# A change to a kernel

A Trainium2 kernel in raw Bass. Each change is traced through the code before it is run; then its result is given, and at the end why.

## The inputs

From the reference program:

~~~python
kernel_name = 'mk_gnn_resnorm_d1_gnn_r32_d19efb'
_drawn_inputs = setup_inputs
def setup_inputs(seed: int=0):
    np.random.seed(seed)
    _w = jnp.asarray
    def _rec_inputs():
        import jax
        import jax.numpy as jnp
        _gk = jax.random.key(seed)
        x = -0.0003713 + 1 * jax.random.normal(jax.random.fold_in(_gk, 1), (50000, 128), jnp.float32)
        src = jax.random.randint(jax.random.fold_in(_gk, 2), (50000,), 0, 50000, jnp.int32)
        dst = jax.random.randint(jax.random.fold_in(_gk, 3), (50000,), 0, 50000, jnp.int32)
        _o = jnp.argsort(dst, stable=True)
        src = src[_o]
        dst = dst[_o]
        edge_weight = jax.random.uniform(jax.random.fold_in(_gk, 12), (50000,), jnp.float32, 0.0, 1)
        return (x, src, dst, edge_weight)
    x, src, dst, edge_weight = _rec_inputs()
    def _L0_gnn_setup():
        import jax, jax.numpy as jnp
        import numpy as np
        N = 3125
        E = 25000
        D = 128
        key = jax.random.key(seed)
        ks = jax.random.split(key, 12)
        s = lambda fan_in: 1.0 / np.sqrt(fan_in)
        return {'h': jax.random.normal(ks[0], (N, D), dtype=jnp.float32), 'w': jax.random.uniform(ks[1], (E,), dtype=jnp.float32), 'src': jax.random.randint(ks[2], (E,), 0, N, dtype=jnp.int32), 'dst': jax.random.randint(ks[3], (E,), 0, N, dtype=jnp.int32), 'W1': jax.random.uniform(ks[4], (2 * D + 1, D), jnp.float32, -s(2 * D + 1), s(2 * D + 1)), 'b1': jnp.zeros((D,), jnp.float32), 'W2': jax.random.uniform(ks[5], (D, D), jnp.float32, -s(D), s(D)), 'b2': jnp.zeros((D,), jnp.float32), 'U1': jax.random.uniform(ks[6], (2 * D, D), jnp.float32, -s(2 * D), s(2 * D)), 'c1': jnp.zeros((D,), jnp.float32), 'U2': jax.random.uniform(ks[7], (D, D), jnp.float32, -s(D), s(D)), 'c2': jnp.zeros((D,), jnp.float32)}
    _L0_gnn_all = _L0_gnn_setup()
    _L0_gnn_in = {k: v for k, v in _L0_gnn_all.items() if k in ('W1', 'b1', 'W2', 'b2', 'U1', 'c1', 'U2', 'c2')}
    del _L0_gnn_all
    return {'x': x, 'src': src, 'dst': dst, 'edge_weight': edge_weight, 'L0_gnn_W1': _L0_gnn_in['W1'], 'L0_gnn_b1': _L0_gnn_in['b1'], 'L0_gnn_W2': _L0_gnn_in['W2'], 'L0_gnn_b2': _L0_gnn_in['b2'], 'L0_gnn_U1': _L0_gnn_in['U1'], 'L0_gnn_c1': _L0_gnn_in['c1'], 'L0_gnn_U2': _L0_gnn_in['U2'], 'L0_gnn_c2': _L0_gnn_in['c2']}
def setup_inputs(seed=0):
    import zlib
    import numpy as np
    out = dict(_drawn_inputs(seed))
    spreads = {'L0_gnn_b1': (0.0, 0.8),
     'L0_gnn_b2': (0.0, 0.573),
     'L0_gnn_c1': (0.0, 0.1),
     'L0_gnn_c2': (0.0, 0.1)}
    factors = {'edge_weight': 64.0}
    for name, (base, spread) in spreads.items():
        noise = np.random.default_rng([zlib.crc32(name.encode()), seed]).standard_normal(out[name].shape)
        drawn = base * np.exp(spread * noise) if base else spread * noise
        out[name] = jnp.asarray(drawn.astype(out[name].dtype))
    for name, factor in factors.items():
        out[name] = (out[name] * factor).astype(out[name].dtype)
    return out
~~~

## The kernel

This version passes the check below. Parts that the changes do not touch are left out, as marked.

~~~python
# ... lines 1 to 7 stand in the diff
    N, D = x.shape
    E = src.shape[0]
    P = 128
    Q = 4
    CH = P * Q
    NC = -(-E // CH)
    assert N == E and D == P and NC % 2 == 0 and NC <= P
    EP = NC * CH
    TAIL = E - (NC - 1) * CH
    TAILP = TAIL // Q
    assert TAIL % Q == 0 and EP > N
    PAD_NODE = EP - 1
    RESTART = -3.0e38
    EPS = 1e-5
    GR = CH // 2
    WIN = 3 * P
    LAST_WIN = N - WIN
    LAST_EWIN = EP - WIN
    DE = D + 4
    NONE = -1.0e6
    NT = -(-N // P)
    PAIRS = 8
    SLOTS = 4
    w_rows = nc.dram_tensor("w_rows", (NC, 9, CH), BF16, kind="Internal").ap()
    restart_rows = nc.dram_tensor("restart_rows", (NC, CH), BF16, kind="Internal").ap()
    place_rows = nc.dram_tensor("place_rows", (NC, CH), F16, kind="Internal").ap()
    dst_rows = nc.dram_tensor("dst_rows", (NC, CH), F32, kind="Internal").ap()
    msg_rows = nc.dram_tensor("msg_rows", (EP, DE), F32, kind="Internal").ap()
    with ExitStack() as ctx:
        def sb(name, shape, dt):
            return ctx.enter_context(nc.sbuf_tensor(name, shape, dt))
        def ps(name):
            return ctx.enter_context(nc.psum_tensor(name, [P, CH], F32))
        def sem(name):
            return ctx.enter_context(nc.semaphore(name))
        ident = sb("ident", [P, P], F32)
        ones = sb("ones", [P, P], F32)
        ones_b = sb("ones_b", [3, P], BF16)
        count_i = sb("count_i", [P, CH], I32)
# ... lines 47 to 56 left out
        b1_col, b2_col, c1_col = sb("b1_col", [P, 1], F32), sb("b2_col", [P, 1], F32), sb("c1_col", [P, 1], F32)
        w1c_f = sb("w1c_f", [3, 2, D], F32)
        w1c_part = sb("w1c_part", [3, 3, D], BF16)
        w1c12 = sb("w1c12", [12, D], BF16)
# ... lines 61 to 68 stand in the diff
        restart_b = sb("restart_b", [NC, CH], BF16)
        place_h = sb("place_h", [NC, CH], F16)
        ends_f = sb("ends_f", [NC, 3, CH], F32)
        src_idx = sb("src_idx", [P, NC, Q], I32)
        end_node = sb("end_node", [P, NC, Q], F32)
        bound_i, bound = sb("bound_i", [NC, 3], I32), sb("bound", [NC, 3], F32)
        last_sq, last_row = sb("last_sq", [NC, NC], F32), sb("last_row", [NC, NC], F32)
        below, found = sb("below", [NC, 3, CH], F32), sb("found", [NC, 3, CH], F32)
        far_i = found[:, 0, :].bitcast(I32)
# ... lines 78 to 84 stand in the diff
        w12 = sb("w12", [12, SLOTS, CH], BF16)
        restart, place = sb("restart", [P, SLOTS, CH], BF16), sb("place", [P, SLOTS, CH], F16)
        window = sb("window", [P, SLOTS, 2, 3, D], F32)
        window_hi, window_lo = sb("window_hi", [P, 2, 2, 3, D], F32R), sb("window_lo", [P, 2, 2, 3, D], F32R)
# ... lines 89 to 91 left out
        bases = sb("bases", [1, 4 * NC], I32)
        win_row_i = sb("win_row_i", [P, 3], I32)
        win_row = sb("win_row", [P, 3], F32)
# ... lines 95 to 98 left out
        any_misfit = sb("any_misfit", [1, 1], I32)
        tile_src, tile_dst = sb("tile_src", [P, 1], I32), sb("tile_dst", [P, 1], I32)
        tile_dst_row, tile_w = sb("tile_dst_row", [P, P], I32), sb("tile_w", [1, P], F32)
# ... lines 102 to 114 left out
        src_ps, hi_ps, hid_ps, msg_ps = ps("src_ps"), ps("hi_ps"), ps("hid_ps"), ps("msg_ps")
        row_ps, lo_ps, small_ps = ps("row_ps"), ps("lo_ps"), ps("small_ps")
        s_const, s_fill, s_lists, s_weights, s_small = (sem(n) for n in ("s_const", "s_fill", "s_lists", "s_weights", "s_small"))
        s_dve = sem("s_dve")
        s_split, s_moved = sem("s_split"), sem("s_moved")
        s_lists_f = sem("s_lists_f")
        s_src_in = [sem(f"s_src_in{k}") for k in range(SLOTS)]
        s_w_in, s_restart_in = [sem(f"s_w_in{k}") for k in range(SLOTS)], [sem(f"s_restart_in{k}") for k in range(SLOTS)]
        s_place_in = [sem(f"s_place_in{k}") for k in range(SLOTS)]
# ... lines 124 to 130 stand in the diff
        s_hid_hi = sem("s_hid_hi")
        s_t_column = sem("s_t_column")
        s_normal, s_enode, s_recip = sem("s_normal"), sem("s_enode"), sem("s_recip")
        s_ehi, s_elo, s_epick, s_epicked = (sem(n) for n in ("s_ehi", "s_elo", "s_epick", "s_epicked"))
        s_ewindow_in, s_x_in = [sem(f"s_ewindow_in{k}") for k in range(SLOTS)], [sem(f"s_x_in{k}") for k in range(SLOTS)]
        s_out = [sem(f"s_out{k}") for k in range(2)]
# ... lines 137 to 146 stand in the diff
        s_t_dve, s_t_max, s_t_max_turned, s_t_rows, s_t_merged = (
            sem(n) for n in ("s_t_dve", "s_t_max", "s_t_max_turned", "s_t_rows", "s_t_merged"))
        s_n_loaded, s_n_agg, s_n_turned, s_n_columns, s_n_upd_mm, s_n_upd, s_n_y_mm, s_n_var, s_n_std, s_n_ready, s_n_out, s_n_dve = (
            sem(n) for n in ("s_n_loaded", "s_n_agg", "s_n_turned", "s_n_columns", "s_n_upd_mm", "s_n_upd", "s_n_y_mm", "s_n_var",
                             "s_n_std", "s_n_ready", "s_n_out", "s_n_dve"))
        t_src_rows, t_dst_rows, t_held = src_rows[:, 0, 0, :], src_rows[:, 0, 1, :], ewindow[:, 0, 0, 0, :]
# ... lines 153 to 156 left out
        def pipeline(eng, stages, tail=P):
            depth = max(lag for lag, _ in stages)
            head = SLOTS * (-(-(depth + SLOTS) // SLOTS))
            rest = head + (NC - SLOTS - head) // SLOTS * SLOTS
            def turn(t, turn_slot):
                for lag, step in stages:
                    c = t - lag
                    if isinstance(t, int) and not 0 <= c < NC:
                        continue
                    step(c, (turn_slot - lag) % SLOTS, tail if isinstance(c, int) and c == NC - 1 else P)
            for t in range(head):
                turn(t, t % SLOTS)
            with eng.Fori(head, rest - SLOTS + 1, SLOTS) as t:
                for k in range(SLOTS):
                    turn(t + k, k)
            for t in range(rest, NC + depth):
                turn(t, t % SLOTS)
# ... lines 174 to 184 left out
            eng.end_ifs()
        def later(c, lag):
            return not isinstance(c, int) or c >= lag
        def landed(c, slot, slots, per=1):
# ... lines 189 to 200 stand in the diff
            pool.memset(eps[:, :], EPS)
            pool.memset(w12[:, :, :], 1.0)
            pool.iota(count_i[:, :], pattern=[[1, CH]], base=0, channel_multiplier=0)
            pool.iota(bound_i[:, :], pattern=[[GR, 3]], base=0, channel_multiplier=CH)
            pool.iota(node_base_i[:, :], pattern=[[CH, NC]], base=0, channel_multiplier=0)
            pool.memset(max_rows[:, :, :, :], 0.0)
            pool.iota(win_row_i[:, :], pattern=[[P, 3]], base=0, channel_multiplier=1).then_inc(s_fill, 1)
# ... lines 208 to 231 stand in the diff
                        pool.nop(nofuse=True)
                        pool.wait_ge(s_epicked, c - 1)
                    pool.nop(nofuse=True)
                    pool.tensor_tensor(window_lo[:, slot % 2, :, :, :], ewindow[:, slot, :, :, 0:D],
# ... lines 236 to 241 stand in the diff
                    pool.nop(nofuse=True)
                    for rows, idx, table in ((t_src_rows, tile_src, x), (t_dst_rows, tile_dst, x), (t_held, tile_dst, msg_rows)):
                        pool.indirect_dma_start(out=rows, out_offset=None, in_=table[:, :],
                                                in_offset=bass.IndirectOffsetOnAxis(ap=idx[:, 0:1].bitcast(U32), axis=0)).then_inc(s_t_gathered, 16)
                    pool.wait_ge(s_t_rows, t + 1)
                    pool.nop(nofuse=True)
                    pool.indirect_dma_start(out=msg_rows[:, :], out_offset=bass.IndirectOffsetOnAxis(ap=tile_dst[:, 0:1].bitcast(U32), axis=0),
                                            in_=t_rows, in_offset=None).then_inc(s_t_merged, 16)
                tiles(pool, merge_edges)
# ... lines 251 to 277 stand in the diff
            sp.dma_start(place_rows, place_h[:, :]).then_inc(s_place_stored, 16)
            sp.dma_start(restart_rows, restart_b[:, :]).then_inc(s_place_stored, 16)
            sp.wait_ge(s_place_stored, 16 * 2)
            sp.wait_ge(s_base, 1)
            def windowed():
                def load(c, slot, parts):
                    if later(c, SLOTS):
                        sp.wait_ge(s_lo, c - SLOTS + 1)
                    for g in range(2):
                        first = sp.value_load(bases[0:1, bass.ds(c + g * NC, 1)], min_val=0, max_val=LAST_WIN)
                        sp.dma_start(window[:, slot, g, :, :], x[bass.ds(first, WIN), :].rearrange("(k p) f -> p k f", p=P)).then_inc(s_window_in[slot], 16)
                    sp.dma_start(place[:, slot, :], place_rows[bass.ds(c, 1), :].to_broadcast([P, CH])).then_inc(s_place_in[slot], 16)
                def load_weights(c, slot, parts):
                    if not later(c, 1):
                        sp.wait_ge(s_fill, 1)
                    if not later(c, 1):
                        sp.wait_ge(s_w_stored, 16 * 3)
                    if later(c, SLOTS):
                        sp.wait_ge(s_hid_mm, c - SLOTS + 1)
                    sp.dma_start(w12[0:9, slot, :], w_rows[bass.ds(c, 1), :, :].rearrange("a r j -> (a r) j")).then_inc(s_w_in[slot], 16)
                def load_restarts(c, slot, parts):
                    if later(c, SLOTS):
                        sp.wait_ge(s_max, c - SLOTS + 1)
                    sp.dma_start(restart[:, slot, :], restart_rows[bass.ds(c, 1), :].to_broadcast([P, CH])).then_inc(s_restart_in[slot], 16)
# ... lines 302 to 304 left out
                sp.wait_ge(s_ebase, 1)
                def load_messages(c, slot, parts):
# ... lines 307 to 309 left out
                    for g in range(2):
                        first = sp.value_load(bases[0:1, bass.ds(c + (2 + g) * NC, 1)], min_val=0, max_val=LAST_EWIN)
                        sp.dma_start(ewindow[:, slot, g, :, :], msg_rows[bass.ds(first, WIN), :].rearrange("(k p) f -> p k f", p=P)).then_inc(s_ewindow_in[slot], 16)
                def load_x(c, slot, parts):
                    if later(c, SLOTS):
                        sp.wait_ge(s_sum, c - SLOTS + 1)
                    sp.dma_start(x_rows[0:parts, slot, :, :].rearrange("p q f -> p (q f)"),
                                 x[bass.ds(c * CH, parts * Q), :].rearrange("(p q) f -> p (q f)", q=Q)).then_inc(s_x_in[slot], 16)
                def store_out(c, slot, parts):
                    sp.wait_ge(s_normal, c + 1)
                    sp.wait_ge(s_out_ready, c + 1)
                    sp.dma_start(out[bass.ds(c * CH, parts * Q), :].rearrange("(p q) f -> p (q f)", q=Q),
                                 out_rows[0:parts, slot % 2, :, :].rearrange("p q f -> p (q f)")).then_inc(s_out[slot % 2], 16)
                pipeline(sp, [(0, load_messages), (0, load_x), (8, store_out)], tail=TAILP)
                for two in range(2):
# ... lines 325 to 331 stand in the diff
                                 max_rows[:, 0, :, :].rearrange("p q f -> p (q f)")).then_inc(s_cleared, 16)
                sp.dma_start(w1c_row[:, :], W1[2 * D:2 * D + 1, :]).then_inc(s_cleared, 16)
                sp.wait_ge(s_cleared, 16 * (NC + 1))
                def load_edges(t, first):
                    if later(t, 1):
                        sp.wait_ge(s_t_merged, 16 * t)
                    sp.dma_start(tile_src[:, :], src[bass.ds(first, P)].rearrange("(p a) -> p a", a=1)).then_inc(s_t_loaded, 16)
                    sp.dma_start(tile_dst[:, :], dst[bass.ds(first, P)].rearrange("(p a) -> p a", a=1)).then_inc(s_t_loaded, 16)
                    sp.dma_start(tile_dst_row[:, :], dst[bass.ds(first, P)].rearrange("(a p) -> a p", a=1).to_broadcast([P, P])).then_inc(s_t_loaded, 16)
                    sp.dma_start(tile_w[:, :], edge_weight[bass.ds(first, P)].rearrange("(a p) -> a p", a=1)).then_inc(s_t_loaded, 16)
                tiles(sp, load_edges)
                sp.wait_ge(s_t_merged, 16 * NT)
                def nodes(t, first):
                    if later(t, 1):
                        sp.wait_ge(s_n_out, 16 * t)
                    sp.dma_start(t_src_rows, x[bass.ds(first, P), :]).then_inc(s_n_loaded, 16)
                    sp.dma_start(t_held, msg_rows[bass.ds(first, P), :]).then_inc(s_n_loaded, 16)
                    sp.wait_ge(s_n_ready, t + 1)
                    sp.dma_start(out[bass.ds(first, P), :], out_rows[:, 0, 0, :]).then_inc(s_n_out, 16)
# ... lines 351 to 354 left out
        def _(act):
            act.dma_start(bias_f[:, 0, 0:D], c2.rearrange("(a f) -> a f", a=1).to_broadcast([3, D])).then_inc(s_small, 16)
            act.dma_start(bias_f[:, 0, D:2 * D], b1.rearrange("(a f) -> a f", a=1).to_broadcast([3, D])).then_inc(s_small, 16)
            act.dma_start(w1c_f[:, 0, :], W1[2 * D:2 * D + 1, :].to_broadcast([3, D])).then_inc(s_small, 16)
            for tile, part in ((w1a, W1[0:D, :]), (w1b, W1[D:2 * D, :]), (w2, W2[:, :]),
                               (u1a, U1[0:D, :]), (u1b, U1[D:2 * D, :]), (u2, U2[:, :])):
                act.dma_start(tile[:, :], part).then_inc(s_weights, 16)
# ... lines 362 to 375 stand in the diff
                    act.wait_ge(s_window_in[slot], landed(c, slot, SLOTS, 2))
                    if later(c, 2):
                        act.wait_ge(s_picked, c - 1)
                    act.activation(window_hi[:, slot % 2, :, :, :].rearrange("p g k f -> p (g k f)"),
                                   window[:, slot, :, :, :].rearrange("p g k f -> p (g k f)"), ACT.Copy).then_inc(s_hi, 1)
                def src_columns(c, slot, parts):
                    act.wait_ge(s_turned, c + 1)
                    if later(c, 2):
                        act.wait_ge(s_hid_mm, c - 1)
                    act.activation(src_hi[:, slot % 2, :], src_ps[:, :], ACT.Copy).then_inc(s_src_T, 1)
                def dst_columns(c, slot, parts):
# ... lines 387 to 389 left out
                    act.activation(dst_hi[:, slot % 2, :], hi_ps[:, :], ACT.Copy)
                    act.activation(dst_lo[:, slot % 2, :], lo_ps[:, :], ACT.Copy).then_inc(s_dst_T, 1)
# ... lines 392 to 401 left out
                def message_rows(c, slot, parts):
                    act.wait_ge(s_max_turned, c + 1)
                    if later(c, 2):
                        act.wait_ge(s_rows_out[slot % 2], landed(c - 2, slot, 2))
# ... lines 406 to 438 left out
                def normalise(c, slot, parts):
# ... lines 440 to 443 left out
                    for q in range(Q - 1):
                        last = act.activation(out_rows[0:parts, two, q, :], sum_rows[0:parts, slot, q, :], ACT.Identity,
                                              bias=shift[0:parts, slot, q:q + 1], scale=rstd[0:parts, slot, q:q + 1])
                    last.then_inc(s_normal, 1)
                pipeline(act, [(0, split_ewindow), (6, normalise), (1, x_columns), (4, deviation), (2, update_hidden), (1, agg_columns)], tail=TAILP)
            def general():
                def edge_columns(t, first):
                    act.wait_ge(s_t_turned, t + 1)
                    act.activation(t_a_T, src_ps[:, 0:P], ACT.Copy)
                    act.activation(t_b_T, hi_ps[:, 0:P], ACT.Copy).then_inc(s_t_columns, 1)
# ... lines 454 to 458 left out
                def node_columns(t, first):
                    act.wait_ge(s_n_turned, t + 1)
                    act.activation(t_a_T, src_ps[:, 0:P], ACT.Copy)
                    act.activation(t_b_T, hi_ps[:, 0:P], ACT.Copy).then_inc(s_n_columns, 1)
# ... lines 463 to 469 left out
        def _(dve):
            steps = [0]
            def own(ins):
                steps[0] += 1
                ins.then_inc(s_dve, 1)
                dve.wait_ge(s_dve, steps[0])
            def split(part, value, rest):
                own(dve.tensor_copy(part(0), value))
                own(dve.tensor_tensor(rest, value, part(0), ALU.subtract))
# ... lines 479 to 488 stand in the diff
            for g in range(2):
                last = dve.tensor_scalar(place_h[:, g * GR:(g + 1) * GR], dst_f[:, g * GR:(g + 1) * GR],
                                         win_base_f[:, g:g + 1], None, ALU.subtract)
            own(last)
            dve.tensor_tensor(ends_f[:, 0, :], dst_i[:, :], prev_i[:, :], ALU.is_lt)
            dve.tensor_scalar(ends_f[:, 2, :], place_h[:, :], float(WIN - 1), None, ALU.is_gt)
            own(dve.tensor_tensor(ends_f[:, 1, :], far_i, dst_i[:, :], ALU.subtract))
            own(dve.tensor_scalar(ends_f[:, 1, :], ends_f[:, 1, :], float(GR), None, ALU.is_lt))
            dve.tensor_reduce(misfits[:, 0:1], ends_f[:, :, :].rearrange("c k j -> c (k j)"), AX.X, ALU.add).then_inc(s_misfits, 1)
            own(dve.tensor_tensor(restart_f[:, :], dst_i[:, :], prev_i[:, :], ALU.not_equal))
            dve.tensor_scalar(restart_b[:, :], restart_f[:, :], RESTART, None, ALU.mult).then_inc(s_restart, 1)
            dve.wait_ge(s_const, 1)
            dve.tensor_copy(bound[:, :], bound_i[:, :])
            dve.tensor_scalar(last_sq[:, :], ones[0:NC, 0:NC], dst_f[:, CH - 1:CH], None, ALU.mult).then_inc(s_last, 1)
            dve.wait_ge(s_misfit_sum, 1)
# ... lines 504 to 511 stand in the diff
                last = dve.tensor_scalar(below[:, k, 0:NC], last_row[:, :], bound[:, k:k + 1], None, ALU.is_lt)
            own(last)
# ... lines 514 to 539 stand in the diff
                    if later(c, 2):
                        dve.wait_ge(s_hid_mm, c - 1)
                    dve.tensor_tensor(src_lo[:, slot % 2, :], src_ps[:, :], src_hi[:, slot % 2, :].bitcast(F32), ALU.subtract).then_inc(s_src_lo, 1)
                def hidden_rest(c, slot, parts):
                    dve.wait_ge(s_hid_hi, c + 1)
                    if later(c, 2):
# ... lines 546 to 555 stand in the diff
                    if later(c, 2):
                        dve.wait_ge(s_picked, c - 1)
                    for k in range(3):
                        last = dve.tensor_scalar(pick[:, two, k, :], place[:, slot, :], win_row[:, k:k + 1], None, ALU.is_equal)
                    last.then_inc(s_pick, 1)
# ... lines 561 to 564 left out
                def run_maximum(c, slot, parts):
                    two = slot % 2
                    dve.wait_ge(s_msg, c + 1)
                    dve.wait_ge(s_restart_in[slot], landed(c, slot, SLOTS))
# ... lines 569 to 572 left out
                    dve.tensor_tensor_scan(
                        max_T[:, two, :], restart[:, slot, :], msg_T[:, two, :],
                        max_T[:, 1 - two, CH - 1:CH] if later(c, 1) else RESTART, ALU.add, ALU.max).then_inc(s_max, 1)
                def node_column(c, slot, parts):
# ... lines 577 to 583 stand in the diff
                own(last)
                own(dve.tensor_reduce(in_row[:, :], below[:, :, :], AX.X, ALU.add))
                own(dve.scalar_tensor_tensor(out=start[:, :], in0=row_f[:, :], scalar=float(CH), in1=in_row[:, :],
                                             op0=ALU.mult, op1=ALU.add))
                dve.tensor_scalar(ewin_base_f[:, :], start[:, 0:2], float(LAST_EWIN), None, ALU.min).then_inc(s_start, 1)
                dve.wait_ge(s_ebase_T, 1)
                dve.tensor_copy(bases[:, 2 * NC:4 * NC], small_ps[0:1, 0:2 * NC]).then_inc(s_ebase, 1)
                def end_nodes(c, slot, parts):
                    dve.wait_ge(s_ewindow_in[slot], landed(c, slot, SLOTS, 2))
                    if later(c, 2):
                        dve.wait_ge(s_epick, c - 1)
                    dve.tensor_scalar(ewin_node[:, slot % 2, :, :], ewindow[:, slot, :, :, D], node_base[:, bass.ds(c, 1)], None,
                                      ALU.subtract).then_inc(s_enode, 1)
                def pick_ends(c, slot, parts):
# ... lines 598 to 601 left out
                    for g in range(2):
                        for k in range(3):
                            last = dve.tensor_scalar(pick[:, two, k, g * GR:(g + 1) * GR], count[:, g * GR:(g + 1) * GR],
                                                     ewin_node[:, two, g, k:k + 1], None, ALU.is_equal)
                    last.then_inc(s_epick, 1)
                def residual(c, slot, parts):
# ... lines 608 to 611 left out
                    dve.tensor_tensor(sum_rows[0:parts, slot, :, :], x_rows[0:parts, slot, :, :],
                                      (msg_ps, row_ps)[slot % 2][0:parts, :].rearrange("p (q f) -> p q f", q=Q), ALU.add).then_inc(s_sum, 1)
                def statistics(c, slot, parts):
                    dve.wait_ge(s_sum, c + 1)
                    for q in range(Q):
                        last = dve.bn_stats(stats[0:parts, slot, q, :], sum_rows[0:parts, slot, q, :])
                    last.then_inc(s_moments, 1)
                def moments(c, slot, parts):
                    dve.wait_ge(s_moments, c + 1)
                    dve.nop(nofuse=True)
                    for q in range(Q):
                        last = dve.bn_aggr(mean_var[0:parts, slot, q, :], stats[0:parts, slot, q, :])
# ... lines 624 to 640 left out
            def general():
                per_tile = 3 * P // PAIRS - 1
                def merge(t, first):
# ... lines 644 to 649 left out
                    for j in range(0, P, PAIRS):
# ... lines 651 to 655 left out
                        last = dve.tensor_reduce(t_max_T[:, j:j + PAIRS], t_pairs, AX.X, ALU.max)
# ... lines 657 to 663 left out
                dve.tensor_scalar(t_rows[:, D:DE], ones[:, 0:DE - D], 1.0, None, ALU.mult).then_inc(s_t_column, 1)
                dve.wait_ge(s_t_column, 1)
                tiles(dve, merge)
                def update(t, first):
# ... lines 668 to 673 left out
                    dve.tensor_scalar(t_dst_rows, t_held[:, 0:D], t_held[:, D:D + 1], None, ALU.mult).then_inc(s_n_agg, 1)
                    dve.wait_ge(s_n_y_mm, t + 1)
                    own_step(dve.tensor_tensor(sum_rows[:, 0, 0, :], t_src_rows, msg_ps[:, 0:D], ALU.add))
                    own_step(dve.bn_stats(stats[:, 0, 0, :], sum_rows[:, 0, 0, :]))
                    dve.nop(nofuse=True)
# ... lines 679 to 681 left out
                    dve.tensor_scalar(out_rows[:, 0, 0, :], sum_rows[:, 0, 0, :], mean_var[:, 0, 0, 0:1], rstd[:, 0, 0:1],
                                      ALU.subtract, ALU.mult).then_inc(s_n_ready, 1)
# ... lines 684 to 686 left out
        def _(pe):
            pe.wait_ge(s_const, 1)
            pe.wait_ge(s_misfits, 1)
            pe.matmul(msg_ps[0:1, 0:1], ones[0:NC, 0:1], misfits[:, :], start=True, stop=True).then_inc(s_misfit_sum, 1)
            for g in range(2):
                last = pe.transpose(row_ps[0:1, g * NC:(g + 1) * NC], win_base_f[:, g:g + 1], ident[0:NC, 0:NC])
# ... lines 693 to 712 stand in the diff
                    if later(c, 1):
                        pe.wait_ge(s_src_lo, c)
                    for q in range(Q):
                        last = pe.transpose(src_ps[:, q * P:(q + 1) * P], src_rows[:, slot, q, :], ident[:, :])
                    last.then_inc(s_turned, 1)
                def pick_rows(c, slot, parts):
# ... lines 719 to 721 left out
                    if later(c, 1):
                        pe.wait_ge(s_dst_T, c)
                    for g in range(2):
                        for k in range(3):
                            for part, bank in ((window_hi, hi_ps), (window_lo, lo_ps)):
                                last = pe.matmul(bank[:, g * GR:(g + 1) * GR], part[:, two, g, k, :], pick[:, two, k, g * GR:(g + 1) * GR],
                                                 start=(k == 0), stop=(k == 2))
                    last.then_inc(s_picked, 1)
# ... lines 730 to 733 left out
                def layer_1(c, slot, parts):
# ... lines 735 to 737 left out
                    pe.wait_ge(s_w_in[slot], landed(c, slot, SLOTS))
# ... lines 739 to 741 left out
                    pe.wait_ge(s_dst_T, c + 1)
# ... lines 743 to 748 left out
                def turn_maxima(c, slot, parts):
# ... lines 750 to 752 left out
                    by_q = max_T[:, slot % 2, :].rearrange("f (p q) -> f q p", q=Q)
                    for q in range(Q):
                        last = pe.transpose(row_ps[:, q * D:(q + 1) * D], by_q[:, q, :], ident[:, :])
# ... lines 756 to 758 left out
                for g in range(2):
                    last = pe.transpose(small_ps[0:1, g * NC:(g + 1) * NC], ewin_base_f[:, g:g + 1], ident[0:NC, 0:NC])
                last.then_inc(s_ebase_T, 1)
                def turn_node_rows(c, slot, parts):
                    pe.wait_ge(s_x_in[slot], landed(c, slot, SLOTS))
                    pe.wait_ge(s_x_T, c) if later(c, 1) else pe.wait_ge(s_src_lo, NC)
                    for q in range(Q):
                        last = pe.transpose(src_ps[:, q * P:q * P + parts], x_rows[0:parts, slot, q, :], ident[0:parts, 0:parts])
                    last.then_inc(s_nturned, 1)
                def pick_ends(c, slot, parts):
# ... lines 769 to 772 left out
                    for g in range(2):
                        for k in range(3):
                            for part, bank in ((window_hi, hi_ps), (window_lo, lo_ps)):
                                last = pe.matmul(bank[:, g * GR:(g + 1) * GR], part[:, two, g, k, :], pick[:, two, k, g * GR:(g + 1) * GR],
# ... lines 777 to 785 left out
                def update_2(c, slot, parts):
# ... lines 787 to 792 left out
                    by_q = hid_T[:, slot % 2, :].rearrange("f (p q) -> f q p", q=Q)
                    for q in range(Q):
                        pe.matmul(bank[:, q * D:(q + 1) * D], ones_b[:, :], c2_3[:, 0:D], start=True, stop=False)
                        last = pe.matmul(bank[:, q * D:(q + 1) * D], by_q[:, q, :], u2[:, :],
# ... lines 797 to 799 left out
            def general():
                def messages(t, first):
                    pe.wait_ge(s_t_gathered, 48 * (t + 1))
                    pe.transpose(src_ps[:, 0:P], t_src_rows, ident[:, :])
                    pe.transpose(hi_ps[:, 0:P], t_dst_rows, ident[:, :]).then_inc(s_t_turned, 1)
# ... lines 805 to 811 left out
                    pe.transpose(row_ps[:, 0:D], t_max_T, ident[:, :]).then_inc(s_t_max_turned, 1)
                tiles(pe, messages)
                def update(t, first):
                    pe.wait_ge(s_n_agg, t + 1)
                    pe.transpose(src_ps[:, 0:P], t_src_rows, ident[:, :])
                    pe.transpose(hi_ps[:, 0:P], t_dst_rows, ident[:, :]).then_inc(s_n_turned, 1)
# ... lines 818 to 825 left out
_INS = ['x', 'src', 'dst', 'edge_weight', 'L0_gnn_W1', 'L0_gnn_b1', 'L0_gnn_W2', 'L0_gnn_b2',
        'L0_gnn_U1', 'L0_gnn_c1', 'L0_gnn_U2', 'L0_gnn_c2']
def kernel(**inputs):
    import numpy as _np
    import concourse.bacc as _bacc
    from concourse import mybir as _mybir
    from concourse.bass_utils import run_bass_kernel_spmd as _run
    nc = _bacc.Bacc("TRN2", target_bir_lowering=False, num_devices=1)
    arrays, args = {}, []
    for name in _INS:
# ... lines 836 to 841 stand in the diff
    r = _run(nc, [arrays], core_ids=[0])
    return r.results[0]["out_0_dram"]
~~~

## The check

Each version is built for the chip and then run in the instruction-level simulator with its race detector on. The run must end, and the outputs must be finite and agree with the reference within bounds. A version can fail by a data race, a semaphore race, a deadlock, NaN or inf, wrong values, a read of memory that it has not written, or a refusal by the build. The simulator fills memory that was never written with NaN and refuses most reads of bytes that still belong to an earlier tile. The race detector takes semaphore waits and drains, with what follows from them, as order. Queue order serves between TensorE's matmuls and transposes, except in the row-tile case below; on another engine it does not order a compute instruction's write after an earlier compute instruction's read, whatever the distance. It also counts as data races, when nothing orders them, two engines on one PSUM bank and 32-partition quadrant, reads included; two matmuls from different row tiles of one tiling mode into one bank and quadrant; and two Pool instructions in which different Q7 cores both read or both write the same 16 partitions, the cores being counted from each operand's start partition. A wait on an engine's compute instruction covers its earlier compute instructions. Most reads of SBUF or PSUM bytes last written under another tensor's name are refused, padding included.

## Change 1, to the kernel above

~~~diff
--- before.py
+++ after.py
@@ -1,7 +1,7 @@
 import concourse.bass as bass
 from concourse import mybir
 from contextlib import ExitStack
-def gnn_layer(nc, x, src, dst, edge_weight, W1, b1, W2, b2, U1, c1, U2, c2, out):
+def gnn_layer(nc, x, src, dst, edge_weight, W1, b1, W2, b2, U1, c1, U2, c2, src_cols, dst_near, dst_far, dst_cols, next_cols, w_rows_in, out):
     F32, F32R, BF16, F16 = mybir.dt.float32, mybir.dt.float32r, mybir.dt.bfloat16, mybir.dt.float16
     I32, U32 = mybir.dt.int32, mybir.dt.uint32
     ALU, ACT, AX = mybir.AluOpType, mybir.ActivationFunctionType, mybir.AxisListType
@@ -61,8 +61,11 @@
         bias_f = sb("bias_f", [3, 2, 2 * D], F32)
         bias_part = sb("bias_part", [3, 3, 2 * D], BF16)
         c2_3 = sb("c2_3", [3, D], BF16)
-        src_i, dst_i, prev_i, next_i = (sb(n, [NC, CH], I32) for n in ("src_i", "dst_i", "prev_i", "next_i"))
-        src_f, dst_f = sb("src_f", [NC, CH], F32), sb("dst_f", [NC, CH], F32)
+        near_i = sb("near_i", [NC, CH + 1], I32)
+        prev_i, dst_i = near_i[:, 0:CH], near_i[:, 1:CH + 1]
+        dst_c, next_c = sb("dst_c", [P, NC, Q], I32), sb("next_c", [P, NC, Q], I32)
+        same_c = sb("same_c", [P, NC, Q], F32)
+        dst_f = sb("dst_f", [NC, CH], F32)
         w_f = sb("w_f", [NC, 3, CH], F32)
         w_part = sb("w_part", [NC, 3, CH], BF16)
         restart_f = sb("restart_f", [NC, CH], F32)
@@ -78,7 +81,6 @@
         row_count, row_f, row_i = sb("row_count", [NC, 3], F32), sb("row_f", [NC, 3], F32), sb("row_i", [NC, 3], I32)
         in_row, start = sb("in_row", [NC, 3], F32), sb("start", [NC, 3], F32)
         node_base_i, node_base = sb("node_base_i", [P, NC], I32), sb("node_base", [P, NC], F32)
-        stage = sb("stage", [P, SLOTS, Q], I32)
         src_rows = sb("src_rows", [P, SLOTS, Q, D], F32)
         src_hi, src_lo = sb("src_hi", [P, 2, CH], F32R), sb("src_lo", [P, 2, CH], F32R)
         dst_hi, dst_lo = sb("dst_hi", [P, 2, CH], F32R), sb("dst_lo", [P, 2, CH], F32R)
@@ -124,7 +126,7 @@
         s_window_in = [sem(f"s_window_in{k}") for k in range(SLOTS)]
         s_base_T, s_base, s_hi, s_lo, s_pick, s_picked = (sem(n) for n in ("s_base_T", "s_base", "s_hi", "s_lo", "s_pick", "s_picked"))
         s_rows_out = [sem(f"s_rows_out{k}") for k in range(2)]
-        s_staged, s_turned, s_src_T, s_dst_T = sem("s_staged"), sem("s_turned"), sem("s_src_T"), sem("s_dst_T")
+        s_turned, s_src_T, s_dst_T = sem("s_turned"), sem("s_src_T"), sem("s_dst_T")
         s_hid_mm, s_hid, s_msg_mm, s_max, s_max_turned, s_rows = (sem(n) for n in ("s_hid_mm", "s_hid", "s_msg_mm", "s_max", "s_max_turned", "s_rows"))
         s_src_lo, s_last, s_last_T, s_found_idx, s_found = (sem(n) for n in ("s_src_lo", "s_last", "s_last_T", "s_found_idx", "s_found"))
         s_msg, s_column, s_t_msg = sem("s_msg"), sem("s_column"), sem("s_t_msg")
@@ -137,10 +139,9 @@
         s_nturned, s_x_T, s_agg_T = sem("s_nturned"), sem("s_x_T"), sem("s_agg_T")
         s_upd_mm, s_upd, s_y_mm, s_sum, s_moments, s_stat, s_std, s_rstd, s_out_ready = (
             sem(n) for n in ("s_upd_mm", "s_upd", "s_y_mm", "s_sum", "s_moments", "s_stat", "s_std", "s_rstd", "s_out_ready"))
-        s_padded, s_dst_lists, s_src_f, s_restart, s_place_stored, s_w_stored, s_ebase_T, s_ebase, s_src_turned, s_ends_T, s_src_idx, s_ends_read = (
-            sem(n) for n in ("s_padded", "s_dst_lists", "s_src_f", "s_restart", "s_place_stored", "s_w_stored", "s_ebase_T", "s_ebase",
-                             "s_src_turned", "s_ends_T", "s_src_idx", "s_ends_read"))
-        s_dst_rows, s_start, s_ends, s_parts = sem("s_dst_rows"), sem("s_start"), sem("s_ends"), sem("s_parts")
+        s_src_list, s_dst_lists, s_restart, s_place_stored, s_w_stored, s_ebase_T, s_ebase, s_end_lists = (
+            sem(n) for n in ("s_src_list", "s_dst_lists", "s_restart", "s_place_stored", "s_w_stored", "s_ebase_T", "s_ebase", "s_end_lists"))
+        s_dst_rows, s_start, s_parts = sem("s_dst_rows"), sem("s_start"), sem("s_parts")
         s_misfits, s_misfit_sum, s_misfit = sem("s_misfits"), sem("s_misfit_sum"), sem("s_misfit")
         s_blank, s_cleared, s_t_loaded, s_t_gathered, s_t_turned, s_t_columns, s_t_hid_mm, s_t_hid, s_t_msg_mm = (
             sem(n) for n in ("s_blank", "s_cleared", "s_t_loaded", "s_t_gathered", "s_t_turned", "s_t_columns", "s_t_hid_mm", "s_t_hid", "s_t_msg_mm"))
@@ -189,12 +190,6 @@
             return ((c - slot % slots) // slots + 1) * 16 * per
         @block.gpsimd
         def _(pool):
-            pool.iota(dst_i[:, :], pattern=[[0, CH]], base=PAD_NODE, channel_multiplier=0)
-            pool.iota(prev_i[:, :], pattern=[[0, CH]], base=PAD_NODE, channel_multiplier=0)
-            pool.iota(far_i, pattern=[[0, CH]], base=2 * EP, channel_multiplier=0)
-            pool.iota(src_i[:, :], pattern=[[0, CH]], base=0, channel_multiplier=0)
-            pool.iota(next_i[:, :], pattern=[[0, CH]], base=PAD_NODE, channel_multiplier=0)
-            pool.memset(w_f[:, 0, :], 0.0).then_inc(s_padded, 1)
             pool.memset(ident[:, :], 0.0)
             pool.memset(ones[:, :], 1.0)
             pool.memset(ones_b[:, :], 1.0)
@@ -208,24 +203,26 @@
             pool.wait_ge(s_fill, 1)
             pool.affine_select(out=ident[:, :], in_=ident[:, :], pattern=[[-1, P]], compare_op=ALU.not_equal,
                                fill=1.0, base=0, channel_multiplier=1).then_inc(s_const, 1)
-            pool.wait_ge(s_found_idx, 1)
-            pool.wait_ge(s_dst_rows, 16)
-            for k in range(3):
-                pool.indirect_dma_start(out=found[:, k, :], out_offset=None, in_=dst_rows[:, :],
-                                        in_offset=bass.IndirectOffsetOnAxis(ap=row_i[:, k:k + 1].bitcast(U32), axis=0)).then_inc(s_found, 16)
+            def gather(c):
+                slot = c % SLOTS
+                for q in range(Q):
+                    pool.indirect_dma_start(
+                        out=src_rows[:, slot, q, :], out_offset=None, in_=x[:, :],
+                        in_offset=bass.IndirectOffsetOnAxis(ap=src_idx[:, c, q:q + 1].bitcast(U32), axis=0),
+                    ).then_inc(s_src_in[slot], 16)
+            pool.wait_ge(s_src_list, 16)
+            for c in range(SLOTS):
+                gather(c)
             def windowed():
-                def gather(c, slot, parts):
-                    pool.wait_ge(s_staged, c + 1)
-                    if later(c, SLOTS):
-                        pool.nop(nofuse=True)
-                        pool.wait_ge(s_turned, c - SLOTS + 1)
-                    pool.nop(nofuse=True)
-                    for q in range(Q):
-                        pool.indirect_dma_start(
-                            out=src_rows[:, slot, q, :], out_offset=None, in_=x[:, :],
-                            in_offset=bass.IndirectOffsetOnAxis(ap=stage[:, slot, q:q + 1].bitcast(U32), axis=0),
-                        ).then_inc(s_src_in[slot], 16)
-                pipeline(pool, [(0, gather)])
+                for c in range(SLOTS, NC):
+                    pool.wait_ge(s_turned, c - SLOTS + 1)
+                    gather(c)
+                    if c == 4 * SLOTS:
+                        pool.wait_ge(s_found_idx, 1)
+                        pool.wait_ge(s_dst_rows, 16)
+                        for k in range(3):
+                            pool.indirect_dma_start(out=found[:, k, :], out_offset=None, in_=dst_rows[:, :],
+                                                    in_offset=bass.IndirectOffsetOnAxis(ap=row_i[:, k:k + 1].bitcast(U32), axis=0)).then_inc(s_found, 16)
                 def ewindow_rest(c, slot, parts):
                     pool.wait_ge(s_ehi, c + 1)
                     if later(c, 2):
@@ -236,6 +233,8 @@
                                        window_hi[:, slot % 2, :, :, :].bitcast(F32), ALU.subtract).then_inc(s_elo, 1)
                 pipeline(pool, [(0, ewindow_rest)], tail=TAILP)
             def general():
+                for k in range(SLOTS):
+                    pool.wait_ge(s_src_in[k], 16 * Q)
                 pool.memset(max_rows[:, 0, :, 0:D], RESTART).then_inc(s_blank, 1)
                 def merge_edges(t, first):
                     pool.wait_ge(s_t_loaded, 64 * (t + 1))
@@ -251,27 +250,12 @@
             choose(pool, general, windowed)
         @block.sync
         def _(sp):
-            sp.wait_ge(s_padded, 1)
-            full = (NC - 1) * CH
-            def row_of(lst, first, end):
-                return lst[first:end].rearrange("(c j) -> c j", c=1)
-            def rows_of(lst, first, end):
-                return lst[first:end].rearrange("(c j) -> c j", j=CH)
-            sp.dma_start(dst_i[0:NC - 1, :], rows_of(dst, 0, full)).then_inc(s_dst_lists, 16)
-            sp.dma_start(dst_i[NC - 1:NC, 0:TAIL], row_of(dst, full, E)).then_inc(s_dst_lists, 16)
-            sp.dma_start(prev_i[0:1, 0:1], row_of(dst, 0, 1)).then_inc(s_dst_lists, 16)
-            sp.dma_start(prev_i[0:1, 1:CH], row_of(dst, 0, CH - 1)).then_inc(s_dst_lists, 16)
-            sp.dma_start(prev_i[1:NC - 1, :], rows_of(dst, CH - 1, full - 1)).then_inc(s_dst_lists, 16)
-            sp.dma_start(prev_i[NC - 1:NC, 0:TAIL], row_of(dst, full - 1, E - 1)).then_inc(s_dst_lists, 16)
-            far_full = (NC - 2) * CH
-            sp.dma_start(far_i[0:NC - 2, :], rows_of(dst, WIN, far_full + WIN)).then_inc(s_dst_lists, 16)
-            sp.dma_start(far_i[NC - 2:NC - 1, 0:E - WIN - far_full], row_of(dst, far_full + WIN, E)).then_inc(s_dst_lists, 16)
-            sp.dma_start(src_i[0:NC - 1, :], rows_of(src, 0, full)).then_inc(s_lists, 16)
-            sp.dma_start(src_i[NC - 1:NC, 0:TAIL], row_of(src, full, E)).then_inc(s_lists, 16)
-            sp.dma_start(w_f[0:NC - 1, 0, :], rows_of(edge_weight, 0, full)).then_inc(s_lists, 16)
-            sp.dma_start(w_f[NC - 1:NC, 0, 0:TAIL], row_of(edge_weight, full, E)).then_inc(s_lists, 16)
-            sp.dma_start(next_i[0:NC - 1, :], rows_of(dst, 1, full + 1)).then_inc(s_lists, 16)
-            sp.dma_start(next_i[NC - 1:NC, 0:TAIL - 1], row_of(dst, full + 1, E)).then_inc(s_lists, 16)
+            sp.dma_start(src_idx[:, :, :], src_cols).then_inc(s_src_list, 16)
+            sp.dma_start(near_i[:, :], dst_near).then_inc(s_dst_lists, 16)
+            sp.dma_start(far_i, dst_far).then_inc(s_dst_lists, 16)
+            sp.dma_start(w_f[:, 0, :], w_rows_in).then_inc(s_lists, 16)
+            sp.dma_start(dst_c[:, :, :], dst_cols).then_inc(s_end_lists, 16)
+            sp.dma_start(next_c[:, :, :], next_cols).then_inc(s_end_lists, 16)
             sp.wait_ge(s_lists_f, 1)
             sp.dma_start(dst_rows, dst_f[:, :]).then_inc(s_dst_rows, 16)
             sp.wait_ge(s_restart, 1)
@@ -325,7 +309,6 @@
                     sp.wait_ge(s_out[two], 16 * (NC // 2))
             def general():
                 sp.wait_ge(s_w_stored, 16 * 3)
-                sp.wait_ge(s_found, 16 * 3)
                 sp.wait_ge(s_blank, 1)
                 with sp.Fori(0, NC) as c:
                     sp.dma_start(msg_rows[bass.ds(c * CH, CH), :].rearrange("(p q) f -> p (q f)", q=Q),
@@ -362,14 +345,13 @@
             for tile, bias in ((b1_col, b1), (b2_col, b2), (c1_col, c1)):
                 act.dma_start(tile[:, :], bias.rearrange("(p a) -> p a", a=1)).then_inc(s_weights, 16)
             act.wait_ge(s_split, 1)
-            act.wait_ge(s_dst_lists, 16 * 8)
+            for k in range(3):
+                act.dma_start(w_rows[:, 3 * k:3 * k + 3, :], w_part[:, :, :]).then_inc(s_w_stored, 16)
+            act.wait_ge(s_split, 2)
             for k in range(3):
                 act.dma_start(w1c12[3 * k:3 * k + 3, :], w1c_part[:, k, :]).then_inc(s_moved, 16)
                 act.dma_start(c2_3[k:k + 1, :], bias_part[0:1, k, 0:D]).then_inc(s_moved, 16)
                 act.dma_start(w1c12[9 + k:10 + k, :], bias_part[0:1, k, D:2 * D]).then_inc(s_moved, 16)
-            act.wait_ge(s_split, 2)
-            for k in range(3):
-                act.dma_start(w_rows[:, 3 * k:3 * k + 3, :], w_part[:, :, :]).then_inc(s_w_stored, 16)
             act.wait_ge(s_weights, 16 * 9)
             def windowed():
                 def split_window(c, slot, parts):
@@ -479,10 +461,7 @@
                 own(dve.tensor_copy(part(1), rest))
                 own(dve.tensor_tensor(value, rest, part(1), ALU.subtract))
                 return dve.tensor_copy(part(2), value)
-            dve.wait_ge(s_small, 16 * 3)
-            split(lambda k: bias_part[:, k, :], bias_f[:, 0, :], bias_f[:, 1, :])
-            split(lambda k: w1c_part[:, k, :], w1c_f[:, 0, :], w1c_f[:, 1, :]).then_inc(s_split, 1)
-            dve.wait_ge(s_dst_lists, 16 * 8)
+            dve.wait_ge(s_dst_lists, 16 * 2)
             dve.tensor_copy(dst_f[:, :], dst_i[:, :]).then_inc(s_lists_f, 1)
             dve.wait_ge(s_lists_f, 1)
             own(dve.tensor_scalar(win_base_f[:, :], dst_f[:, :].rearrange("c (g j) -> c g j", g=2)[:, :, 0], float(LAST_WIN), None, ALU.min))
@@ -504,8 +483,11 @@
             dve.tensor_scalar(any_misfit[:, :], msg_ps[0:1, 0:1], float(EP - E), None, ALU.is_gt).then_inc(s_misfit, 1)
             dve.wait_ge(s_base_T, 1)
             dve.tensor_copy(bases[:, 0:2 * NC], row_ps[0:1, 0:2 * NC]).then_inc(s_base, 1)
-            dve.wait_ge(s_lists, 16 * 6)
-            dve.tensor_copy(src_f[:, :], src_i[:, :]).then_inc(s_src_f, 1)
+            dve.wait_ge(s_lists, 16)
+            split(lambda k: w_part[:, k, :], w_f[:, 0, :], w_f[:, 1, :]).then_inc(s_split, 1)
+            dve.wait_ge(s_small, 16 * 3)
+            split(lambda k: bias_part[:, k, :], bias_f[:, 0, :], bias_f[:, 1, :])
+            split(lambda k: w1c_part[:, k, :], w1c_f[:, 0, :], w1c_f[:, 1, :]).then_inc(s_split, 1)
             dve.wait_ge(s_last_T, 1)
             own(dve.tensor_copy(last_row[:, :], small_ps[0:NC, 0:NC]))
             for k in range(3):
@@ -514,26 +496,17 @@
             own(dve.tensor_reduce(row_count[:, :], below[:, :, 0:NC], AX.X, ALU.add))
             own(dve.tensor_scalar(row_f[:, :], row_count[:, :], float(NC - 1), None, ALU.min))
             dve.tensor_copy(row_i[:, :], row_f[:, :]).then_inc(s_found_idx, 1)
-            by_q = "p (q c) -> p c q"
-            dve.wait_ge(s_src_turned, 1)
-            dve.tensor_copy(src_idx[:, :, :], src_ps[:, 0:NC * Q].rearrange(by_q, q=Q)).then_inc(s_src_idx, 1)
-            dve.wait_ge(s_src_idx, 1)
-            for c in range(SLOTS):
-                dve.tensor_copy(stage[:, c, 0:Q], src_idx[:, c, :]).then_inc(s_staged, 1)
-            split(lambda k: w_part[:, k, :], w_f[:, 0, :], w_f[:, 1, :]).then_inc(s_split, 1)
-            own(dve.tensor_tensor(ends_f[:, 0, :], dst_i[:, :], next_i[:, :], ALU.is_equal))
-            dve.scalar_tensor_tensor(out=ends_f[:, 1, :], in0=ends_f[:, 0, :], scalar=NONE, in1=dst_f[:, :],
-                                     op0=ALU.mult, op1=ALU.add).then_inc(s_ends, 1)
+            dve.wait_ge(s_end_lists, 16 * 2)
+            own(dve.tensor_tensor(same_c[:, :, :], dst_c[:, :, :], next_c[:, :, :], ALU.is_equal))
+            dve.scalar_tensor_tensor(out=end_node[:, :, :], in0=same_c[:, :, :], scalar=NONE, in1=dst_c[:, :, :],
+                                     op0=ALU.mult, op1=ALU.add)
             dve.wait_ge(s_weights, 16 * 9)
             for whole, hi, lo in ((w1a, w1a_hi, w1a_lo), (w1b, w1b_hi, w1b_lo), (w2, w2_hi, w2_lo), (u1b, u1b_hi, u1b_lo)):
                 own(dve.tensor_copy(hi[:, :], whole[:, :]))
                 dve.tensor_tensor(lo[:, :], whole[:, :], hi[:, :].bitcast(F32), ALU.subtract).then_inc(s_parts, 1)
             dve.tensor_copy(count[:, :], count_i[:, :])
             dve.tensor_copy(node_base[:, :], node_base_i[:, :])
-            dve.tensor_copy(win_row[:, :], win_row_i[:, :])
-            dve.wait_ge(s_ends_T, 1)
-            dve.tensor_copy(end_node[:, :, :], hi_ps[:, 0:NC * Q].rearrange(by_q, q=Q)).then_inc(s_ends_read, 1)
-            dve.wait_ge(s_ends_read, 1)
+            own(dve.tensor_copy(win_row[:, :], win_row_i[:, :]))
             def windowed():
                 def src_rest(c, slot, parts):
                     dve.wait_ge(s_src_T, c + 1)
@@ -546,10 +519,6 @@
                         dve.wait_ge(s_msg_mm, c - 1)
                     dve.scalar_tensor_tensor(out=hid_lo[:, slot % 2, :], in0=hid_ps[:, :], scalar=0.0, in1=hid_hi[:, slot % 2, :].bitcast(F32),
                                              op0=ALU.max, op1=ALU.subtract).then_inc(s_hid, 1)
-                def next_indices(c, slot, parts):
-                    if not isinstance(c, int) or c + SLOTS < NC:
-                        dve.wait_ge(s_src_in[slot], landed(c, slot, SLOTS, Q))
-                        dve.tensor_copy(stage[:, slot, 0:Q], src_idx[:, bass.ds(c + SLOTS, 1), :].rearrange("p a q -> p (a q)")).then_inc(s_staged, 1)
                 def pick_columns(c, slot, parts):
                     two = slot % 2
                     dve.wait_ge(s_place_in[slot], landed(c, slot, SLOTS))
@@ -577,7 +546,7 @@
                     if later(c, 2):
                         dve.wait_ge(s_rows_out[slot % 2], landed(c - 2, slot, 2))
                     dve.tensor_copy(max_rows[:, slot % 2, :, D], end_node[:, bass.ds(c, 1), :].rearrange("p a q -> p (a q)")).then_inc(s_column, 1)
-                pipeline(dve, [(0, next_indices), (4, run_maximum), (1, src_rest), (2, hidden_rest), (0, pick_columns), (5, node_column)])
+                pipeline(dve, [(4, run_maximum), (1, src_rest), (2, hidden_rest), (0, pick_columns), (5, node_column)])
                 dve.wait_ge(s_found, 16 * 3)
                 for k in range(3):
                     last = dve.tensor_scalar(below[:, k, :], found[:, k, :], bound[:, k:k + 1], None, ALU.is_lt)
@@ -693,20 +662,10 @@
             last.then_inc(s_base_T, 1)
             pe.wait_ge(s_last, 1)
             pe.matmul(small_ps[0:NC, 0:NC], last_sq[:, :], ident[0:NC, 0:NC], start=True, stop=True).then_inc(s_last_T, 1)
-            pe.wait_ge(s_src_f, 1)
-            for q in range(Q):
-                last = pe.transpose(src_ps[:, q * NC:(q + 1) * NC], src_f[:, q * P:(q + 1) * P], ident[0:NC, 0:NC])
-            last.then_inc(s_src_turned, 1)
-            pe.wait_ge(s_ends, 1)
-            ends_by_q = ends_f[:, 1, :].rearrange("c (p q) -> c q p", q=Q)
-            for q in range(Q):
-                last = pe.transpose(hi_ps[:, q * NC:(q + 1) * NC], ends_by_q[:, q, :], ident[0:NC, 0:NC])
-            last.then_inc(s_ends_T, 1)
             pe.wait_ge(s_weights, 16 * 9)
             pe.wait_ge(s_moved, 16 * 9)
             pe.wait_ge(s_fill, 1)
             pe.wait_ge(s_parts, 4)
-            pe.wait_ge(s_ends_read, 1)
             def windowed():
                 def turn_rows(c, slot, parts):
                     pe.wait_ge(s_src_in[slot], landed(c, slot, SLOTS, Q))
@@ -836,6 +795,25 @@
         a = _np.ascontiguousarray(inputs[name])
         arrays[f"in_{name}_dram"] = a
         args.append(nc.dram_tensor(f"in_{name}_dram", a.shape, _mybir.dt.from_np(a.dtype), kind="ExternalInput").ap())
+    n = inputs['dst'].shape[0]
+    chunks = -(-n // 512)
+    pad = chunks * 512 - n
+    src, dst = _np.asarray(inputs['src']), _np.asarray(inputs['dst'])
+    last = _np.full(pad + 1, chunks * 512 - 1, dst.dtype)
+    beyond = _np.full(pad + 384, 2 * chunks * 512, dst.dtype)
+    near = _np.concatenate([dst[:1], dst, last])
+    laid = {
+        "src_cols": _np.pad(src, (0, pad)).reshape(chunks, 4, 128).transpose(2, 0, 1),
+        "dst_near": _np.lib.stride_tricks.sliding_window_view(near, 513)[0:chunks * 512:512],
+        "dst_far": _np.concatenate([dst, beyond])[384:384 + chunks * 512].reshape(chunks, 512),
+        "dst_cols": near[1:1 + chunks * 512].reshape(chunks, 128, 4).transpose(1, 0, 2),
+        "next_cols": near[2:2 + chunks * 512].reshape(chunks, 128, 4).transpose(1, 0, 2),
+        "w_rows_in": _np.pad(_np.asarray(inputs['edge_weight']), (0, pad)).reshape(chunks, 512),
+    }
+    for name, a in laid.items():
+        a = _np.ascontiguousarray(a)
+        arrays[f"in_{name}_dram"] = a
+        args.append(nc.dram_tensor(f"in_{name}_dram", a.shape, _mybir.dt.from_np(a.dtype), kind="ExternalInput").ap())
     x = inputs['x']
     out = nc.dram_tensor("out_0_dram", tuple(x.shape), _mybir.dt.float32, kind="ExternalOutput").ap()
     gnn_layer(nc, *args, out)
~~~

### Trace

1. Hunks in order.
   - Signature gains six laid-out inputs.
   - `src_i`, `dst_i`, `prev_i`, `next_i`, `src_f` go. `near_i` [98, 513], with `prev_i` and `dst_i` as slices of it, and `dst_c`, `next_c`, `same_c` [128, 98, 4] come. `stage` goes.
   - Semaphores: `s_staged`, `s_padded`, `s_src_f`, `s_src_turned`, `s_src_idx`, `s_ends*` go; `s_src_list` and `s_end_lists` come.
   - Pool: padding iotas go; `gather` is unrolled in Python and reads `src_idx` directly; the `found` gathers move to c == 16; `general` waits for `s_src_in`.
   - SP: 14 list DMAs become 6; the `s_found` wait in `general` goes.
   - ACT: the order of `w_rows` and `s_moved` stores swaps; the `s_dst_lists` wait goes.
   - DVE: splits move and swap; `src_idx` and `end_node` no longer come from PSUM; `next_indices` goes.
   - PE: two sets of transposes and three waits go.
   - Host: six arrays are built.

2. Constants: NC = 98, EP = 50176, TAIL = 336, pad = 176, PAD_NODE = 50175. `near` has 1 + 50000 + 177 = 50178 elements. The 513-wide view has 49666 rows; step 512 gives starts 0 to 49664, so 98 rows. Row c holds `dst[512c-1]` and then 512 destinations; row 0 starts with `dst[0]`. These match the old `prev_i` and `dst_i` except at the first padded edge, where prev was 50175 and is now `dst[49999]`. Does that matter? `is_lt` stays false there; `not_equal` adds one restart, so the scan value becomes max(state - 3e38, msg), finite. The pad's end node is examined in step 4.

3. `dst_far`: 50000 + 560 elements, sliced [384:50560], gives 50176. Row 96 gets real values for 49616 - 49152 = 464 places and 100352 after, as the old bound `E - WIN - far_full` did. Misfit total: pads have place 50175 - 49616 = 559 > 383, that is 176 counts, equal to `float(EP - E)`; far minus dst for pads is 50177, not below 256. The `is_gt` test therefore stays false for pads alone, and `windowed` is still chosen.

4. `dst_cols[p, c, q] = dst[512c + 4p + q]`, the same as the removed `"c (p q) -> c q p"` transposes. `near[2:50178]` has 50176 elements, so `next_cols` fits. Edge 49999 sees next = 50175 and is an end; pads see equality and get 50175 - 1e6, never picked. `src_cols[p, c, q] = src[512c + 128q + p]` equals the removed `src_f[:, q*P:(q+1)*P]` transposes rearranged to p c q. The argument order of `laid` matches the signature, and all dtypes are int32 or float32 like their tiles.

5. Legality of `end_node`: in0 `same_c` is F32, in1 `dst_c` is I32, output F32, all SBUF, all from partition 0. The Trainium skill says VectorE computes in fp32 and converts integer operands, exact below 2^24; 50175 and 949825 fit. Both SBUF inputs start in quadrant 0, so the hang rule does not apply. `near_i[:, 1:]` starts 4 bytes in, aligned for int32.

6. Is `end_node` ordered before `node_column`? The write has no `own`, but it is followed by `own(dve.tensor_copy(hi...))` and finally `own(dve.tensor_copy(win_row...))`. The wait on the last covers `end_node`, `count`, `node_base` and `win_row`. `same_c` is itself owned before its reader. The DMA operands wait on `s_end_lists` 32, both transfers in full.

7. Pool start: `wait_ge(s_src_list, 16)` meets the single full DMA of `src_idx`. Four chunks then issue to slots 0 to 3, four DMAs each, 64 per `s_src_in[slot]`. At c = 4 the wait is `s_turned` 1: chunk 0's four transposes are complete, so slot 0 is free. c = 16 waits for 13, c = 97 waits for 94 (chunk 93, slot 1). PE's `turn_rows` wait is `landed(c, slot, 4, 4)`: 64 for c = 0, 128 for c = 4. Could chunk c+4's increments fill chunk c's count? They are issued only after PE has passed chunk c's wait, so no. The slot's previous DMA writes are ordered through the same chain.

8. Index form: `src_idx[:, c, q:q + 1]` with a Python c is a [128, 1] column, as `stage[:, slot, q:q+1]` was. The dropped nops stood in dynamic-loop bodies; the first form of `found` gathers already issued indirect DMAs directly after two plain waits with constants.

9. `found` gathers at c = 16: `found[:, 0, :]` holds `far_i`. DVE's read of `far_i` is owned, well before `row_i` increments `s_found_idx`, for which Pool waits. `dst_rows` is awaited with `s_dst_rows` 16. Can Pool block here for ever? `s_found_idx` comes from DVE before its `choose`, needing `s_dst_lists`, `s_const`, `s_misfit_sum`, `s_base_T`, `s_lists`, `s_small` and `s_last_T`; none depends on Pool beyond `s_const`. DVE's later `wait_ge(s_found, 48)` follows its first pipeline, which needs only gathers Pool goes on issuing after c = 16. No cycle.

10. `general`: `s_found` is no longer incremented there and its only printed wait there is gone. The four early gathers write `src_rows`, which aliases `t_src_rows` and `t_dst_rows`; Pool waits 64 on each slot before `s_blank`, so later gathers and SP's loads follow through `s_blank`. This branch is not taken with these inputs.

11. Splits: DVE waits `s_lists` 16 (one DMA), splits `w_f`, then `s_split` = 1; then `s_small` 48 and the bias splits, `s_split` = 2. ACT stores `w_part` after 1, and `w1c_part` and `bias_part` after 2. The unowned last copy of the bias split is covered by the later increment. ACT's three `s_small` loads precede its waits, so nothing circles. `w_f` plane 0 is loaded whole, 98 x 512, with zero pads; plane 1 is written before it is read.

12. Removed PE waits. `msg_ps`, `row_ps` and `small_ps` were read by DVE for the misfit, bases and `last_row`. Does anything still keep PE off these banks? `wait_ge(s_parts, 4)` does: those increments come after all three DVE reads. `src_ps` and `hi_ps` now have no setup use, so the first `turn_rows` and `pick_rows` have no earlier reader to await. Other removed order: ACT's `s_dst_lists` wait guarded nothing ACT reads in the printed lines.

13. Without `next_indices`, the DVE pipeline's greatest lag is still 5, so head stays 12 and the loop bounds are unchanged. Space shrinks: about 10 KiB per partition leaves, about 6.8 KiB comes. SP no longer needs `s_padded`, since no iota or memset touches the loaded tiles, and full-width DMAs write every row that is read.

14. Weighing: no certain fault and no possible one was found in the printed lines. The riskiest new access is the unrolled gather writing `src_rows[:, slot, q, :]` while PE may still be reading that slot; `pool.wait_ge(s_turned, c - SLOTS + 1)` closes it. What remains uncertain is the left-out code, and how the builder takes the mixed int32 and fp32 operands. The forecast is a pass.

Verdict before the run: it passes the check (chance of passing: 86 in 100).

### Result

The version passed the check. It also gave the right result on a Trainium2 chip.

## Why change 1 passed

A near version failed with a data race:

~~~text
RaceCondition: Single-core race (core 0)
READ(win_row) without proper synchronization with prior op WRITE(win_row) which is DVE instruction #50, but this READ is only synchronized with DVE instructions through #46.
Prior Instruction I-4429 : DVE TensorCopy out=[dt.float32@win_row_set:[[3, 128], [1, 3]]] in=[dt.int32@win_row_i_set:[[3, 128], [1, 3]]] 
[cut]
~~~

From that version to this one:

~~~diff
--- before.py
+++ after.py
@@ -507,5 +507,5 @@
             dve.tensor_copy(count[:, :], count_i[:, :])
             dve.tensor_copy(node_base[:, :], node_base_i[:, :])
-            dve.tensor_copy(win_row[:, :], win_row_i[:, :])
+            own(dve.tensor_copy(win_row[:, :], win_row_i[:, :]))
             def windowed():
                 def src_rest(c, slot, parts):
~~~

The weak point is `win_row`. VectorE writes it just before the pipeline, and `pick_columns` reads `win_row[:, k:k + 1]` as a per-partition scalar. In the kernel before the change, the copy into `win_row` had no `own`, but the copy into `end_node` followed it and ended in `dve.wait_ge(s_ends_read, 1)`. A wait on an engine's compute instruction covers its earlier compute instructions, so `win_row` was safe. The change deletes that wait along with the PSUM route. `own(dve.tensor_copy(win_row[:, :], win_row_i[:, :]))` replaces it and also covers `count`, `node_base` and `end_node`.

The near version lacks only this `own`. Its message names the `win_row` write as DVE instruction #50, with the read synchronized only through #46. That fits the code: the last owned `hi` copy is likely #46, followed by its `lo` subtract, `count`, `node_base` and `win_row`. The cut message does not name the reader; likely it is the `tensor_scalar` in `pick_columns`.

The deciding rule comes from the message and the check: VectorE queue order does not order this read after the write. The Trainium skill's VectorE page agrees: the drain does not make a same-engine read-after-write safe, and a per-partition scalar was read stale on trn2. Whether the near version goes wrong on a chip is not run.

The trace in hindsight. The forecast was right. Step 6 decided it: the wait on the owned `win_row` copy covers `end_node`, `count`, `node_base` and `win_row`. It did not say that the deleted `s_ends_read` wait used to do this.

Step 13 is false at "about 6.8 KiB comes": 2052 bytes for `near_i` and three times 1568 make 6756 bytes, 6.6 KiB. The other numbers recount correctly.

Step 14 ranked the `src_rows` gather as riskiest, while the near run failed at `win_row`. Its doubt about mixed int32 and fp32 operands is settled: the build accepted them and the chip gave the right result. Step 10's branch is not run with these inputs. Step 12's remark on ACT's removed wait rested on printed lines only.

To carry over. When a change removes a VectorE instruction together with the semaphore wait on it, list every earlier unwaited VectorE write which that wait also covered, and find the new wait that orders each before its first reader, per-partition scalars included.
